# A change to a kernel

A Trainium2 kernel in raw Bass. Each change is traced through the code before it is run; then its result is given, and at the end why.

## The inputs

From the reference program:

~~~python
kernel_name = 'mk_vit_tower_d2_tok_img512_r4_47bc6d'
~~~

The reference program's inputs, by name, type and shape:

~~~text
x: float32 [128, 3, 176, 208]
L0_tok_W: float32 [128, 768]
L0_tok_b: float32 [128]
L0_tok_cls_token: float32 [1, 1, 128]
L0_tok_pos_emb: float32 [1, 144, 1]
L0_attn_ln_w: float32 [128]
L0_attn_ln_b: float32 [128]
L0_attn_in_proj_w: float32 [768, 128]
L0_attn_in_proj_b: float32 [768]
L0_attn_conv_w: float32 [256, 1, 4]
L0_attn_conv_b: float32 [256]
L0_attn_delta_w: float32 [256, 128]
L0_attn_delta_b: float32 [256]
L0_attn_state_mix: float32 [256]
L0_attn_skip_scale: float32 [256]
L0_attn_out_proj_w: float32 [128, 256]
L0_attn_out_proj_b: float32 [128]
L0_ffn_mr_w: float32 [3, 128, 128]
L0_ffn_mr_b: float32 [3, 128]
L0_ffn_mv_w: float32 [3, 128, 128]
L0_ffn_mv_b: float32 [3, 128]
L0_ffn_mv_alpha: float32 [3]
L0_ffn_gate_w: float32 [128, 8]
L0_ffn_gate_b: float32 [8]
L0_ffn_e_w1: float32 [8, 128, 512]
L0_ffn_e_b1: float32 [8, 512]
L0_ffn_e_w2: float32 [8, 512, 128]
L0_ffn_e_b2: float32 [8, 128]
L0_ffn_ln1_g: float32 [128]
L0_ffn_ln1_b: float32 [128]
L0_ffn_ln2_g: float32 [128]
L0_ffn_ln2_b: float32 [128]
L0_ffn_ln3_g: float32 [128]
L0_ffn_ln3_b: float32 [128]
L1_attn_w_qkv: float32 [128, 384]
L1_attn_b_qkv: float32 [384]
L1_attn_w_out: float32 [128, 128]
L1_attn_b_out: float32 [128]
L1_ffn_Wg: float32 [128, 16]
L1_ffn_bg: float32 [16]
L1_ffn_We: float32 [16, 128, 128]
L1_ffn_be: float32 [16, 128]
~~~

## The kernel

This version passes the check below. Parts that the changes do not touch are left out, as marked.

~~~python
from contextlib import ExitStack
import numpy as np
import concourse.bass as bass
from concourse import mybir
F32 = mybir.dt.float32
I32 = mybir.dt.int32
BF16 = mybir.dt.bfloat16
ALU = mybir.AluOpType
ACT = mybir.ActivationFunctionType
AX_X = mybir.AxisListType.X
D = 128
PATCH = 16
# ... lines 13 to 15 left out
NPATCH = GW * GH
S = NPATCH + 1
IMGS = 4
T = IMGS * S
# ... lines 20 to 23 left out
FF = 512
FC = FF // 128
BLK = 512
CB = BLK // 128
HEADS = 8
HD = D // HEADS
WIN = 32
QB = 16
NQB = S // QB
KW = 96
KPAD = 224
NWIN = (NQB + 1) // 2
UB = 4
NU = IMGS * NQB // UB
NI = 2 * IMGS
E2 = 16
EPS = 1e-5
OUT = 1e30
# ... lines 42 to 73 left out
def const_tiles():
    p = np.arange(128)
    same_head = (p[:, None] // HD == p[None, :] // HD)
    band = np.full((128, NQB, KW), OUT, np.float32)
# ... lines 78 to 82 left out
    band = np.concatenate([band, band[:, :UB - 1]], axis=1)
# ... lines 84 to 99 left out
def build(nc, images, a):
    tokens, REGION, NB = sizes(images)
    ITERS = images // (2 * IMGS)
# ... lines 103 to 106 left out
    with ExitStack() as ctx:
        def sem(name):
            return ctx.enter_context(nc.semaphore(name))
        def sems(name):
            return [sem(f"{name}{s}") for s in range(2)]
        def sb(name, shape, dt=F32, where=ctx):
            return where.enter_context(nc.sbuf_tensor(name, shape, dt))
# ... lines 114 to 117 left out
        P = [[ctx.enter_context(nc.psum_tensor(f"psum{s}{k}", [128, 2, 512], F32)) for k in range(2)]
             for s in range(2)]
        def pv(s, k):
            return P[s][k][:, :, 0:T2]
        def two(ap):
            return ap.rearrange("p (g n) -> p g n", g=2)
        def four(ap):
            return ap.rearrange("p (m n) -> p m n", m=IMGS)
# ... lines 126 to 133 left out
        def C(name):
            o, n = cw[name]
            return cst[:, o:o + n]
# ... lines 137 to 139 left out
        def V(name, k=0):
            o, n = COLS[name]
            return col[:, o + k:o + k + 1]
# ... lines 143 to 151 left out
        loaded = sem("loaded")
        prep = sem("prep")
        prep_act = sem("prep_act")
        prep_pe = sem("prep_pe")
        consts_ready = sem("consts_ready")
        centered, squared, variance = sems("centered"), sems("squared"), sems("variance")
        logvar, rstd, normed = sems("logvar"), sems("rstd"), sems("normed")
        held = {"sync": sem("held_sync"), "pool": sem("held_pool")}
# ... lines 160 to 171 left out
        def ln_act_square(act, s, sq, k):
            act.wait_ge(centered[s], k + 1)
            nc.scalar.activation(two(sq), pv(s, 1), ACT.Square).then_inc(squared[s], 1)
        def ln_act_rstd(act, s, r, k, kr):
            act.wait_ge(variance[s], k + 1)
            nc.scalar.activation(two(r), pv(s, 0), ACT.Ln, bias=eps_col[:, 0:1]).then_inc(logvar[s], 1)
            act.wait_ge(logvar[s], kr + 1)
            nc.scalar.activation(r, r, ACT.Exp, scale=-0.5).then_inc(rstd[s], 1)
# ... lines 180 to 216 left out
        x_landed, tok_done, embedded = sems("x_landed"), sems("tok_done"), sems("embedded")
        res_done = sems("res_done")
        unit_done, unit_act = sems("unit_done"), sems("unit_act")
        delta_step = sems("delta_step")
        mix_step = sems("mix_step")
        out_done, h1_ready, h1_stored = sems("out_done"), sems("h1_ready"), sems("h1_stored")
        ffn_step, mr_done = sems("ffn_step"), sems("mr_done")
        mv_done, gelu_done = sems("mv_done"), sems("gelu_done")
        x2_stored, logits_done = sems("x2_stored"), sems("logits_done")
        turned, rows_ready, route_step = sems("turned"), sems("rows_ready"), sems("route_step")
        wexp_done, rank_done, slots_ready, scattered = (sems("wexp_done"), sems("rank_done"), sems("slots_ready"),
                                                        sems("scattered"))
        chosen_new = sem("chosen_new")
# ... lines 230 to 237 left out
        def a_sync(sp):
# ... lines 239 to 255 left out
            for s in range(2):
                sp.wait_ge(h1_stored[s], 16 * ITERS)
                sp.wait_ge(x2_stored[s], 16 * ITERS)
# ... lines 259 to 313 left out
        def a_prep_scalar(act):
            act.wait_ge(loaded, 16 * NLOADS)
            o, _ = COLS["state_mix"]
            nc.scalar.activation(decay[:], col[:, o:o + 2], ACT.Tanh, scale=0.5).then_inc(prep_act, 1)
            act.wait_ge(consts_ready, 1)
            nc.scalar.activation(alpha[:], alpha[:], ACT.Exp).then_inc(prep_act, 1)
# ... lines 320 to 410 left out
                    nc.tensor.matmul(dst, C("before")[0:G, :], picks[s][:], start=True, stop=False)
                    for g in range(NG - 1):
                        nc.tensor.matmul(dst[:, g + 1:NG, :], C("ones")[0:G, 0:G],
                                         picks[s][:, g:g + 1, :].to_broadcast([G, NG - 1 - g, E]),
                                         start=False, stop=False)
                    nc.tensor.matmul(dst, C("ones")[0:G, 0:G], chosen[:].unsqueeze(1).to_broadcast([G, NG, E]),
                                     start=False, stop=True).then_inc(rank_done[s], 1)
        ROUTE = 25
        def a_scalar(act):
# ... lines 420 to 422 left out
            with act.Fori(0, ITERS) as i:
                for s in range(2):
                    ln_act_square(act, s, sq[s][:], LNA * i)
                for s in range(2):
                    act.wait_ge(variance[s], LNA * i + 1)
                    nc.scalar.activation(two(ra[s][:]), pv(s, 0), ACT.Ln, bias=eps_col[:, 0:1]).then_inc(logvar[s], 1)
# ... lines 429 to 431 left out
                    nc.scalar.activation(ra[s][:], ra[s][:], ACT.Exp, scale=-0.5).then_inc(rstd[s], 1)
                    act.wait_ge(logvar[s], RSA * i + 2)
                    nc.scalar.activation(rb[s][:], rb[s][:], ACT.Exp, scale=-0.5).then_inc(rstd[s], 1)
                for u in range(8):
                    for s in range(2):
                        act.wait_ge(unit_done[s], 8 * i + u + 1)
                        half = u not in DRIVE
                        ins = nc.scalar.activation(two(unit[s][u][:]), pv(s, u % 2), ACT.Tanh,
                                                   bias=(in_half if half else in_bias)[:, u:u + 1],
                                                   scale=0.5 if half else 1.0)
                        if u in PROJ:
                            ins = nc.scalar.activation(two(zproj[s][u - PROJ[0]][:]), pv(s, u % 2), ACT.Identity,
                                                       bias=in_bias[:, u:u + 1])
# ... lines 445 to 451 left out
                for k in range(3):
                    for s in range(2):
                        act.wait_ge(mv_done[s], 3 * i + k + 1)
                        nc.scalar.activation(two(view[s][k][:]), pv(s, k % 2), ACT.Gelu_apprx_tanh,
                                             bias=V("mv_b", k)).then_inc(gelu_done[s], 1)
# ... lines 457 to 467 left out
                for s in range(2):
                    act.wait_ge(route_step[s], ROUTE * i + 14)
                    nc.scalar.activation(wexp[s][:], wexp[s][:], ACT.Exp).then_inc(wexp_done[s], 1)
        def a_vector(v):
            a_prep_vector(v)
            with v.Fori(0, ITERS) as i:
# ... lines 474 to 480 left out
                for s in range(2):
                    v.wait_ge(rstd[s], RSA * i + 1)
                    v.tensor_tensor(two(xn1[s][:]), pv(s, 1), two(ra[s][:]), ALU.mult).then_inc(normed[s], 1)
                    v.wait_ge(rstd[s], RSA * i + 2)
                    v.tensor_tensor(two(xn2[s][:]), pv(s, 1), two(rb[s][:]), ALU.mult).then_inc(normed[s], 1)
                for c in range(2):
# ... lines 487 to 509 left out
                    for s in range(2):
                        v.wait_ge(mix_step[s], MIX * (2 * i + c) + 5 + IMGS)
                        v.tensor_tensor(acc[s][c][:], acc[s][c][:], unit[s][DRIVE[c]][:], ALU.add
                                        ).then_inc(mix_step[s], 1)
                    for s in range(2):
                        v.wait_ge(mix_step[s], MIX * (2 * i + c) + 6 + IMGS)
# ... lines 516 to 524 left out
                for s in range(2):
                    v.wait_ge(rstd[s], RSA * i + 3)
                    v.tensor_tensor(two(x0[s][:]), pv(s, 1), two(ra[s][:]), ALU.mult).then_inc(ffn_step[s], 1)
# ... lines 528 to 535 left out
                for s in range(2):
                    v.wait_ge(mr_done[s], i + 1)
                    v.scalar_tensor_tensor(out=two(pre[s][:]), in0=pv(s, 0), scalar=mr_bias[:, 0:1],
                                           in1=two(x0[s][:]), op0=ALU.add, op1=ALU.add).then_inc(ffn_step[s], 1)
# ... lines 540 to 543 left out
                for s in range(2):
                    v.wait_ge(ffn_step[s], FFN * i + 5)
                    v.tensor_scalar(x1[s][:], x1[s][:], V("ln1_b"), None, ALU.add).then_inc(ffn_step[s], 1)
# ... lines 547 to 559 left out
                for s in range(2):
                    v.wait_ge(ffn_step[s], FFN * i + 10)
                    v.tensor_scalar(x2[s][:], x2[s][:], V("ln2_b"), None, ALU.add).then_inc(ffn_step[s], 1)
                a_route(v, i)
        def a_route(v, i):
# ... lines 565 to 567 left out
            done = [[0, 0]]
# ... lines 569 to 619 left out
        def a_pool(pool):
# ... lines 621 to 645 left out
            for s in range(2):
                pool.wait_ge(scattered[s], 16 * 2 * NG * ITERS)
# ... lines 648 to 663 left out
        count_done, table_step, table_ready = sem("count_done"), sem("table_step"), sem("table_ready")
        out_rows_step, zero_filled = sem("out_rows_step"), sem("zero_filled")
        w_landed, r_landed, block_stored = sems("w_landed"), sems("r_landed"), sems("block_stored")
        in_turned, xt_ready, hid_done, hid_ready = (sems("in_turned"), sems("xt_ready"), sems("hid_done"),
                                                    sems("hid_ready"))
        y_done, yt_ready, out_turned, rows_out_ready = (sems("y_done"), sems("yt_ready"), sems("out_turned"),
                                                        sems("rows_out_ready"))
# ... lines 671 to 673 left out
        def b_sync(sp):
            sp.wait_ge(table_ready, 1)
            for s in range(2):
                sp.wait_ge(scattered[s], 16 * 2 * NG * ITERS)
# ... lines 678 to 709 left out
        def b_tensor(pe):
            pe.wait_ge(chosen_new, 2 * ITERS)
            for s in range(2):
                pe.wait_ge(rows_ready[s], 2 * ITERS)
                pe.wait_ge(slots_ready[s], ITERS)
            nc.tensor.matmul(YB[0][:, 0:E], C("ones")[0:G, :], chosen[:], start=True, stop=True).then_inc(count_done, 1)
# ... lines 716 to 762 left out
        def b_scalar(act):
            act.preload_act_table(ACT.Gelu_apprx_tanh)
            with act.Fori(0, NB // 2) as i:
                for s in range(2):
                    for c in range(FC):
# ... lines 768 to 770 left out
                        nc.scalar.activation(hid[s][:, c, :], HB[s][c % 2], ACT.Gelu_apprx_tanh,
                                             bias=w_blk[s][:, FF + FC * D + c:FF + FC * D + c + 1]
                                             ).then_inc(hid_ready[s], 1)
        def b_vector(v):
# ... lines 775 to 783 left out
            chain(v.tensor_tensor(over[:], count[:].unsqueeze(2).to_broadcast([128, E, KMAX]),
                                  R("kblk").unsqueeze(1).to_broadcast([128, E, KMAX]), ALU.is_gt))
            chain(v.tensor_reduce(nblk[:], over[:], AX_X, ALU.add))
            chain(v.tensor_tensor_scan(ends[:], ones_e[:], nblk[:], 0.0, ALU.mult, ALU.add))
            blk = R("blk")[0:1, :]
            chain(v.tensor_tensor(past[:], blk.unsqueeze(2).to_broadcast([1, NB, E]),
                                  ends[0:1, :].unsqueeze(1).to_broadcast([1, NB, E]), ALU.is_ge))
            chain(v.tensor_reduce(blk_e[:], past[:], AX_X, ALU.add))
            chain(v.tensor_tensor(past[:], past[:], nblk[0:1, :].unsqueeze(1).to_broadcast([1, NB, E]), ALU.mult))
            chain(v.tensor_reduce(blk_done[:], past[:], AX_X, ALU.add))
# ... lines 794 to 832 left out
            v.wait_ge(block_stored[1], 16 * (NB // 2 - 1))
            v.tensor_copy(rows_out[1][:].rearrange("p c d -> p (c d)"), TB[1]).then_inc(rows_out_ready[1], 1)
        mem_b.close()
        mem_c = ExitStack()
        def pair_c(name, shape, dt=F32):
# ... lines 838 to 844 stand in the diff
        place, wdiag = pair_c("place", [G, 2 * NG], I32), pair_c("wdiag", [G, 2 * NG, G])
        sqc, rc, prec = pair_c("sqc", [128, T]), pair_c("rc", [128, T]), pair_c("prec", [128, T])
        x3, h2, h3, xm = pair_c("x3", [128, T]), pair_c("h2", [128, T]), pair_c("h3", [128, T]), pair_c("xm", [128, T])
        xpad, kpad = pair_c("xpad", [128, IMGS, KPAD]), pair_c("kpad", [128, IMGS, KPAD])
# ... lines 849 to 860 stand in the diff
                         sb("p16", [NI, E2], F32, mem_c))
        m16, b16, g16, gdiag = (sb("m16", [NI, 1], F32, mem_c), sb("b16", [NI, 1], F32, mem_c),
                                sb("g16", [NI, 1], F32, mem_c), sb("gdiag", [NI, NI], F32, mem_c))
        pick_i = sb("pick_i", [NI, 1], I32, mem_c)
        gate_bc = sb("gate_bc", [128, NI], F32, mem_c)
        wsel = pair_c("wsel", [128, IMGS, D + 1])
        outs = pair_c("outs", [128, T])
        loaded_c, c_ready = sem("loaded_c"), sem("c_ready")
        h_landed, choice_step, gathered = sems("h_landed"), sems("choice_step"), sems("gathered")
        moe_done, trunk_step = sems("moe_done"), sems("trunk_step")
        qk_done, qk_ready = sems("qk_done"), sems("qk_ready")
        val_done, val_ready, qdiag_ready = sems("val_done"), sems("val_ready"), sems("qdiag_ready")
# ... lines 873 to 879 stand in the diff
        last_done, out_step, out_stored = sems("last_done"), sems("out_step"), sems("out_stored")
        LNC = 3
        LN0 = LNA * ITERS
        RS0 = RSA * ITERS
# ... lines 884 to 893 stand in the diff
            trunk(0)
            attention(0, last=False, more=True)
            tail(0)
            trunk(1)
            if ITERS > 2:
                with eng.Fori(1, ITERS - 1) as i:
                    attention(i, last=True, more=True)
                    tail(i)
                    trunk(i + 1)
            attention(ITERS - 1, last=True, more=False)
            tail(ITERS - 1)
        def c_sync(sp):
            for dst, src in ((w_qkv, "w_qkv"), (w_att, "w_att"), (w_g, "w_g")):
# ... lines 907 to 911 left out
            def store(q):
                for s in range(2):
                    hold(sp, out_step[s], (IMGS + 1) * (q + 1))
                    sp.dma_start(a["out"][:, a_range(q, s)], outs[s][:]).then_inc(out_stored[s], 16)
            def attention(i, last, more):
                if more:
# ... lines 918 to 924 left out
            def tail(i):
                hold(sp, pick_step, PICK * i + 6)
                for s in range(2):
                    for m in range(IMGS):
                        n = s * IMGS + m
                        e = sp.value_load(pick_i[n:n + 1, 0:1], min_val=0, max_val=E2 - 1)
                        sp.dma_start(wsel[s][:, m, :], a["w_last"][bass.DynSlice(e * 128, 128), :]
# ... lines 932 to 934 left out
            store(ITERS - 1)
            for s in range(2):
                sp.wait_ge(out_stored[s], 16 * ITERS)
        def c_pool(pool):
# ... lines 939 to 944 left out
            def attention(i, last, more):
                todo = [(s, k) for s in range(2) for k in range(2 * NG)] if more else []
                for u, s in ITEMS:
                    if u == 0:
                        pool.wait_ge(qk_ready[s], 2 * i + 1)
                    if u >= 2:
                        pool.wait_ge(scores_done[s], NU * i + u - 1)
                    pool.tensor_tensor(
                        qdiag[s][u % 2][:],
                        qs[s][:, u * UB * QB:(u + 1) * UB * QB].rearrange("p (b q) -> p b q", b=UB).unsqueeze(2)
# ... lines 955 to 961 stand in the diff
                                hold(pool, moe_done[s2], i + 1)
                            gather(i + 1, s2, k)
                        todo = todo[2:]
                assert not todo
            for s in range(2):
                pool.wait_ge(choice_step[s], 1)
                for k in range(2 * NG):
                    gather(0, s, k)
            c_steps(pool, lambda n: None, attention, lambda i: None)
        def c_tensor(pe):
# ... lines 972 to 977 stand in the diff
                    pe.wait_ge(choice_step[s], 2 * n + 2)
                    if not fresh:
                        pe.wait_ge(logvar[s], RS0 + LNC * n)
                    for g in range(NG):
                        dst = P[s][0][:, g // 3, (g % 3) * G:(g % 3 + 1) * G]
# ... lines 983 to 987 left out
            def trunk(n):
# ... lines 989 to 993 left out
                if not first(n):
                    for s in range(2):
                        pe.wait_ge(tail_step[s], TAIL * n)
                    nc.tensor.matmul(P[0][0][0:NI, 0, 0:E2], means[:], w_g[:], start=True, stop=True
# ... lines 998 to 1001 left out
                for s in range(2):
                    pe.wait_ge(trunk_step[s], TRUNK * n + 3)
                    ln_pe(pe, s, h2[s][:], LN0 + LNC * n + 1)
                for s in range(2):
                    ln_pe_var(pe, s, sqc[s][:], LN0 + LNC * n + 1)
                for k in range(2):
                    for s in range(2):
                        if k == 0:
                            pe.wait_ge(trunk_step[s], TRUNK * n + 4)
                        for g in range(2):
                            last = nc.tensor.matmul(
                                P[s][k][:, g, 0:T2].rearrange("p (m n) -> p m n", m=2), w_qkv[:, k * D:(k + 1) * D],
                                xpad[s][:, 2 * g:2 * g + 2, WIN:WIN + S], start=True, stop=True)
                        last.then_inc(qk_done[s], 1)
                for r in range(NWIN):
                    for s in range(2):
                        if r < 4:
                            pe.wait_ge(qk_ready[s], 2 * n + (1 if r < 2 else 2))
                        else:
                            pe.wait_ge(val_ready[s], NWIN * n + r - 3)
                        for w in range(UB):
                            b = r * UB + w
                            m, j = b // NWIN, b % NWIN
                            last = nc.tensor.matmul(P[s][(r // 2) % 2][0:KW, r % 2, w * D:(w + 1) * D],
                                                    xpad[s][:, m, j * WIN:j * WIN + KW], w_qkv[:, 2 * D:3 * D],
                                                    start=True, stop=True)
# ... lines 1028 to 1038 stand in the diff
                                                four(xm[s][:])[:, m, :], start=True, stop=True)
                    last.then_inc(last_done[s], 1)
# ... lines 1041 to 1097 stand in the diff
                        done = nc.tensor.matmul(P[s][0][:, g, 0:T2], w_att[:], two(att[s][:])[:, g, :],
                                                start=True, stop=True)
                    done.then_inc(proj_done[s], 1)
                for s in range(2):
                    pe.wait_ge(tail_step[s], TAIL * i + 1)
                    ln_pe(pe, s, h3[s][:], LN0 + LNC * i + 2)
                for s in range(2):
                    ln_pe_var(pe, s, sqc[s][:], LN0 + LNC * i + 2)
                if more:
# ... lines 1107 to 1113 left out
            for s in range(2):
                pe.wait_ge(tail_step[s], TAIL * ITERS)
            nc.tensor.matmul(P[0][0][0:NI, 0, 0:E2], means[:], w_g[:], start=True, stop=True).then_inc(router_pe, 1)
            last_layer(ITERS - 1)
        def c_scalar(act):
            act.preload_act_table_set("natural_log_exp_and_others")
            act.wait_ge(c_ready, 1)
            def norm(n, k):
                for s in range(2):
                    ln_act_square(act, s, sqc[s][:], LN0 + LNC * n + k)
                for s in range(2):
                    ln_act_rstd(act, s, rc[s][:], LN0 + LNC * n + k, RS0 + LNC * n + k)
            def trunk_rest(n):
                norm(n, 1)
                for s in range(2):
                    act.wait_ge(qk_done[s], 2 * n + 1)
                    nc.scalar.activation(two(qs[s][:]), pv(s, 0), ACT.Identity, bias=q_neg[:, 0:1],
                                         scale=-float(HD) ** -0.5).then_inc(qk_ready[s], 1)
                for s in range(2):
                    act.wait_ge(qk_done[s], 2 * n + 2)
                    nc.scalar.activation(two_two(kpad[s][:])[:, :, :, WIN:WIN + S], pv4(s, 1), ACT.Identity,
                                         bias=V("k_b")).then_inc(qk_ready[s], 1)
                for r in range(NWIN):
                    for s in range(2):
                        act.wait_ge(val_done[s], NWIN * n + r + 1)
                        nc.scalar.activation(val[s][:, r * UB:(r + 1) * UB, :].rearrange("p w d -> p (w d)"),
                                             P[s][(r // 2) % 2][0:KW, r % 2, :], ACT.Copy).then_inc(val_ready[s], 1)
            def attention(i, last, more):
# ... lines 1142 to 1164 stand in the diff
                act.wait_ge(pick_step, PICK * i + 7)
                nc.scalar.activation(p16[:], l16[:], ACT.Exp, accum_out=g16[:]).then_inc(pick_exp, 1)
            def trunk_and_pick(n):
                for s in range(2):
                    ln_act_square(act, s, sqc[s][:], LN0 + LNC * n)
                if not first(n):
# ... lines 1171 to 1175 left out
            pick(ITERS - 1)
        def c_vector(v):
            v.wait_ge(loaded_c, 16 * 3)
            for s in range(2):
                v.memset(xpad[s][:], 0.0)
                v.memset(kpad[s][:], 0.0)
            v.tensor_copy(band[:], C("band"))
# ... lines 1183 to 1193 stand in the diff
                                    w.unsqueeze(2).to_broadcast([G, 2 * NG, G]), ALU.mult).then_inc(choice_step[s], 1)
            def pre(n):
                for s in range(2):
                    v.wait_ge(moe_done[s], n + 1)
                    v.wait_ge(h_landed[s], 32 * n + 32)
                    v.tensor_tensor(two(prec[s][:]), pv(s, 0), two(x2c[s][:]), ALU.add).then_inc(trunk_step[s], 1)
            def trunk(n):
                for s in range(2):
                    v.wait_ge(rstd[s], RS0 + LNC * n + 1)
                    v.scalar_tensor_tensor(out=two(x3[s][:]), in0=pv(s, 1), scalar=V("ln3_g"), in1=two(rc[s][:]),
                                           op0=ALU.mult, op1=ALU.mult).then_inc(trunk_step[s], 1)
                for s in range(2):
                    v.wait_ge(trunk_step[s], TRUNK * n + 2)
                    v.scalar_tensor_tensor(out=h2[s][:], in0=x3[s][:], scalar=V("ln3_b"), in1=h1c[s][:],
                                           op0=ALU.add, op1=ALU.add).then_inc(trunk_step[s], 1)
                for s in range(2):
                    v.wait_ge(rstd[s], RS0 + LNC * n + 2)
# ... lines 1211 to 1263 stand in the diff
                    v.tensor_tensor(two(xm[s][:]), pv(s, 1), two(rc[s][:]), ALU.mult).then_inc(tail_step[s], 1)
            def router(i):
                for s in range(2):
                    v.wait_ge(tail_step[s], TAIL * i + 2)
                    v.tensor_reduce(means[:, s * IMGS:(s + 1) * IMGS], four(xm[s][:]), AX_X, ALU.add
                                    ).then_inc(tail_step[s], 1)
# ... lines 1270 to 1276 stand in the diff
                    router(n - 1)
# ... lines 1278 to 1284 stand in the diff
                ins.then_inc(pick_step, 1)
                done[0] += 1
            def settle():
                v.wait_ge(pick_step, PICK * i + done[0])
            v.wait_ge(router_pe, 2 * i + 1)
            step(v.scalar_tensor_tensor(out=l16[:], in0=P[0][0][0:NI, 0, 0:E2], scalar=1.0 / S, in1=RR("bg")[0:NI, :],
                                        op0=ALU.mult, op1=ALU.add))
            settle()
            step(v.tensor_reduce(m16[:], l16[:], AX_X, ALU.max))
            settle()
            step(v.scalar_tensor_tensor(out=c16[:], in0=l16[:], scalar=m16[:, 0:1], in1=R("rev16")[0:NI, :],
                                        op0=ALU.is_equal, op1=ALU.mult))
            settle()
            step(v.tensor_reduce(b16[:], c16[:], AX_X, ALU.max))
# ... lines 1299 to 1304 left out
            step(v.reciprocal(g16[:], g16[:]))
            settle()
            step(v.tensor_scalar(gdiag[:], C("ident")[0:NI, 0:NI], g16[:, 0:1], None, ALU.mult))
            assert done[0] == PICK
        mem_c.close()
# ... lines 1310 to 1334 left out
def kernel(**inputs):
# ... lines 1336 to 1339 left out
    steps = images // IMGS
    def chunks(w, n):
        return w.reshape(n, 128)
    x = f["x"].reshape(steps, IMGS, CHANNELS, GW, PATCH, GH, PATCH).transpose(0, 2, 4, 6, 1, 3, 5)
    x = x.reshape(steps, KC, 128, IMGS * NPATCH).transpose(0, 2, 1, 3)
    w_tok = f["L0_tok_W"].reshape(D, PATCH, PATCH, CHANNELS).transpose(3, 1, 2, 0).reshape(KC, 128, D).transpose(1, 0, 2)
    in_w, in_b = f["L0_attn_in_proj_w"].reshape(6, 128, D), f["L0_attn_in_proj_b"].reshape(6, 128)
# ... lines 1347 to 1388 left out
~~~

## The check

Each version is built for the chip and then run in the instruction-level simulator with its race detector on. The run must end, and the outputs must be finite and agree with the reference within bounds. A version can fail by a data race, a semaphore race, a deadlock, NaN or inf, wrong values, a read of memory that it has not written, or a refusal by the build. The simulator fills memory that was never written with NaN and refuses most reads of bytes that still belong to an earlier tile. The race detector takes semaphore waits and drains, with what follows from them, as order. Queue order serves between TensorE's matmuls and transposes, except in the row-tile case below; on another engine it does not order a compute instruction's write after an earlier compute instruction's read, whatever the distance. It also counts as data races, when nothing orders them, two engines on one PSUM bank and 32-partition quadrant, reads included; two matmuls from different row tiles of one tiling mode into one bank and quadrant; and two Pool instructions in which different Q7 cores both read or both write the same 16 partitions, the cores being counted from each operand's start partition. A wait on an engine's compute instruction covers its earlier compute instructions. Most reads of SBUF or PSUM bytes last written under another tensor's name are refused, padding included.

## Change 1, to the kernel above

~~~diff
--- before.py
+++ after.py
@@ -838,7 +838,7 @@
             return pair(name, shape, dt, mem_c)
         w_qkv, w_att, w_g = (sb("w_qkv", [128, 3 * D], F32, mem_c), sb("w_att", [128, D], F32, mem_c),
                              sb("w_g", [128, E2], F32, mem_c))
-        q_neg = sb("q_neg", [128, 1], F32, mem_c)
+        q_neg, att_bias = sb("q_neg", [128, 1], F32, mem_c), sb("att_bias", [128, 1], F32, mem_c)
         band, ident_h = sb("band", [128, cw["band"][1]], BF16, mem_c), sb("ident_h", [128, 128], BF16, mem_c)
         h1c, x2c = pair_c("h1c", [128, T]), pair_c("x2c", [128, T])
         ycho = pair_c("ycho", [G, 2 * NG, D])
@@ -849,12 +849,11 @@
         qs = pair_c("qs", [128, T])
         val = pair_c("val", [KW, IMGS * NWIN, D])
         qdiag = [[sb(f"qdiag{s}{k}", [128, UB, HEADS, QB], F32, mem_c) for k in range(2)] for s in range(2)]
-        ex = pair_c("ex", [128, UB, KW])
-        smin = pair_c("smin", [128, UB])
+        ex = [[sb(f"ex{s}{k}", [128, UB, KW], F32, mem_c) for k in range(2)] for s in range(2)]
+        smin = [[sb(f"smin{s}{k}", [128, UB], F32, mem_c) for k in range(2)] for s in range(2)]
         ssum = [[sb(f"ssum{s}{k}", [128, UB], F32, mem_c) for k in range(2)] for s in range(2)]
-        qsel = pair_c("qsel", [128, UB, QB])
         ex_t = pair_c("ex_t", [KW, UB, 128])
-        own = pair_c("own", [128, UB, 128])
+        own = pair_c("own", [128, UB, HEADS, QB])
         att = pair_c("att", [128, T])
         means = sb("means", [128, NI], F32, mem_c)
         l16, c16, p16 = (sb("l16", [NI, E2], F32, mem_c), sb("c16", [NI, E2], F32, mem_c),
@@ -873,7 +872,8 @@
         scores_done, min_ready, ex_ready = sems("scores_done"), sems("min_ready"), sems("ex_ready")
         soft_step = sems("soft_step")
         ext_done, ext_ready, pv_done, own_ready = sems("ext_done"), sems("ext_ready"), sems("pv_done"), sems("own_ready")
-        heads_done, att_ready, proj_done = sems("heads_done"), sems("att_ready"), sems("proj_done")
+        att_ready, proj_done = sems("att_ready"), sems("proj_done")
+        bias_done = sem("bias_done")
         tail_step, router_pe, pick_step, pick_exp = (sems("tail_step"), sem("router_pe"), sem("pick_step"),
                                                      sem("pick_exp"))
         gate_ready, wsel_landed = sem("gate_ready"), sems("wsel_landed")
@@ -884,10 +884,13 @@
         TRUNK = 4
         TAIL = 3
         SOFT = 2
+        AHEAD = 3
         PICK = 9
         ITEMS = [(u, s) for u in range(NU) for s in range(2)]
         def item(j):
             return ITEMS[j] if 0 <= j < len(ITEMS) else None
+        def score_bank(u, s):
+            return (P[s][0][:, 0, 0:UB * KW], P[s][1][:, 1, 0:UB * KW])[u % 2]
         def first(n):
             return isinstance(n, int) and n == 0
         def c_steps(eng, trunk, attention, tail):
@@ -955,7 +958,7 @@
                         .to_broadcast([128, UB, HEADS, QB]),
                         C("head_rows").unsqueeze(1).unsqueeze(3).to_broadcast([128, UB, HEADS, QB]),
                         ALU.mult).then_inc(qdiag_ready[s], 1)
-                    if u >= 2:
+                    if u >= 3:
                         for s2, k in todo[:2]:
                             if k == 0:
                                 hold(pool, choice_step[s2], 2 * i + 3)
@@ -972,6 +975,7 @@
             pe.wait_ge(c_ready, 1)
             for s in range(2):
                 pe.wait_ge(rows_out_ready[s], NB // 2)
+            nc.tensor.matmul(P[1][1][:, 1, 0:1], w_att[:], V("v_b"), start=True, stop=True).then_inc(bias_done, 1)
             def moe(n, fresh):
                 for s in range(2):
                     pe.wait_ge(gathered[s], 16 * 2 * NG * (n + 1))
@@ -1028,11 +1032,11 @@
                         last.then_inc(val_done[s], 1)
             def last_layer(q):
                 pe.wait_ge(pick_step, PICK * (q + 1))
-                nc.tensor.matmul(P[0][1][:, 0, 0:NI], C("ones")[0:NI, :], gdiag[:], start=True, stop=True
+                nc.tensor.matmul(P[1][1][:, 0, 0:NI], C("ones")[0:NI, :], gdiag[:], start=True, stop=True
                                  ).then_inc(router_pe, 1)
-                for s in (1, 0):
+                for s in range(2):
                     pe.wait_ge(wsel_landed[s], 16 * IMGS * (q + 1))
-                    if s == 0:
+                    if s == 1:
                         pe.wait_ge(gate_ready, q + 1)
                     for m in range(IMGS):
                         last = nc.tensor.matmul(P[s][1][:, m // 2, (m % 2) * S:(m % 2 + 1) * S], wsel[s][:, m, 0:D],
@@ -1041,57 +1045,53 @@
             def attention(i, last, more):
                 def scores(u, s):
                     pe.wait_ge(qdiag_ready[s], NU * i + u + 1)
+                    if u == 1 and last:
+                        pe.wait_ge(out_step[s], (IMGS + 1) * (i - 1) + IMGS)
                     b0 = (u * UB) % NQB
-                    nc.tensor.matmul(P[s][0][:, 0, 0:UB * KW], ident_h[:], band[:, b0 * KW:(b0 + UB) * KW],
-                                     start=True, stop=False)
+                    bank = score_bank(u, s)
+                    nc.tensor.matmul(bank, ident_h[:], band[:, b0 * KW:(b0 + UB) * KW], start=True, stop=False)
                     for b in range(UB):
                         n = u * UB + b
                         m, qb = n // NQB, n % NQB
-                        last = nc.tensor.matmul(P[s][0][:, 0, b * KW:(b + 1) * KW],
+                        done = nc.tensor.matmul(bank[:, b * KW:(b + 1) * KW],
                                                 qdiag[s][u % 2][:, b, :, :].rearrange("p h q -> p (h q)"),
                                                 kpad[s][:, m, WIN * (qb // 2):WIN * (qb // 2) + KW],
                                                 start=False, stop=(b == UB - 1))
-                    last.then_inc(scores_done[s], 1)
+                    done.then_inc(scores_done[s], 1)
                 def turn(u, s):
-                    pe.wait_ge(ex_ready[s], NU * i + u + 1)
+                    pe.wait_ge(soft_step[s], SOFT * (NU * i + u + 1))
                     for b in range(UB):
-                        last = nc.tensor.transpose(P[s][0][0:KW, 1, b * 128:(b + 1) * 128], ex[s][:, b, :],
+                        done = nc.tensor.transpose(P[s][0][0:KW, 1, b * 128:(b + 1) * 128], ex[s][u % 2][:, b, :],
                                                    C("ident"))
-                    last.then_inc(ext_done[s], 1)
+                    done.then_inc(ext_done[s], 1)
                 def values(u, s):
                     pe.wait_ge(ext_ready[s], NU * i + u + 1)
-                    for b in range(UB):
+                    if u:
+                        pe.wait_ge(own_ready[s], NU * i + u)
+                    b = 0
+                    while b < UB:
                         n = u * UB + b
-                        m, qb = n // NQB, n % NQB
-                        last = nc.tensor.matmul(P[s][1][:, 0, b * 128:(b + 1) * 128], ex_t[s][:, b, :],
-                                                val[s][:, m * NWIN + qb // 2, :], start=True, stop=True)
-                    last.then_inc(pv_done[s], 1)
-                def heads(u, s):
-                    pe.wait_ge(own_ready[s], NU * i + u + 1)
-                    pe.wait_ge(soft_step[s], SOFT * (NU * i + u + 1))
-                    if u:
-                        pe.wait_ge(att_ready[s], NU * i + u)
-                    for b in range(UB):
-                        last = nc.tensor.matmul(P[s][1][:, 1, b * QB:(b + 1) * QB], own[s][:, b, :],
-                                                qsel[s][:, b, :], start=True, stop=True)
-                    last.then_inc(heads_done[s], 1)
+                        m, j = n // NQB, n % NQB // 2
+                        c = 2 if b + 1 < UB and n % NQB % 2 == 0 and n % NQB + 1 < NQB else 1
+                        done = nc.tensor.matmul(P[s][1][:, 0, b * 128:(b + c) * 128], val[s][:, m * NWIN + j, :],
+                                                ex_t[s][:, b:b + c, :].rearrange("p b r -> p (b r)"),
+                                                start=True, stop=True)
+                        b += c
+                    done.then_inc(pv_done[s], 1)
                 for s in range(2):
                     pe.wait_ge(val_ready[s], NWIN * (i + 1))
                     scores(0, s)
                 if last:
                     last_layer(i - 1)
-                for j in range(len(ITEMS) + 2):
+                for j in range(2, AHEAD):
+                    scores(*item(j))
+                for j in range(len(ITEMS) + 1):
                     if item(j):
                         turn(*item(j))
-                    if item(j + 2):
-                        scores(*item(j + 2))
+                    if item(j + AHEAD):
+                        scores(*item(j + AHEAD))
                     if item(j - 1):
-                        u, s = item(j - 1)
-                        if u == 0 and last:
-                            pe.wait_ge(out_step[s], (IMGS + 1) * (i - 1) + IMGS)
-                        values(u, s)
-                    if item(j - 2):
-                        heads(*item(j - 2))
+                        values(*item(j - 1))
                 for s in range(2):
                     pe.wait_ge(att_ready[s], NU * (i + 1))
                     for g in range(2):
@@ -1142,23 +1142,18 @@
                 def exps(u, s):
                     act.wait_ge(min_ready[s], NU * i + u + 1)
                     for b in range(UB):
-                        done = nc.scalar.activation(ex[s][:, b, :], P[s][0][:, 0, b * KW:(b + 1) * KW], ACT.Exp,
-                                                    bias=smin[s][:, b:b + 1], scale=-1.0,
+                        done = nc.scalar.activation(ex[s][u % 2][:, b, :], score_bank(u, s)[:, b * KW:(b + 1) * KW],
+                                                    ACT.Exp, bias=smin[s][u % 2][:, b:b + 1], scale=-1.0,
                                                     accum_out=ssum[s][u % 2][:, b:b + 1])
                     done.then_inc(ex_ready[s], 1)
-                for j in range(-2, len(ITEMS) + 2):
+                for j in range(-AHEAD, len(ITEMS)):
                     if item(j):
                         u, s = item(j)
                         act.wait_ge(ext_done[s], NU * i + u + 1)
                         nc.scalar.activation(ex_t[s][:].rearrange("p b r -> p (b r)"), P[s][0][0:KW, 1, :], ACT.Copy
                                              ).then_inc(ext_ready[s], 1)
-                    if item(j + 2):
-                        exps(*item(j + 2))
-                    if item(j - 2):
-                        u, s = item(j - 2)
-                        act.wait_ge(heads_done[s], NU * i + u + 1)
-                        nc.scalar.activation(att[s][:, u * UB * QB:(u + 1) * UB * QB], P[s][1][:, 1, 0:UB * QB],
-                                             ACT.Identity, bias=V("v_b")).then_inc(att_ready[s], 1)
+                    if item(j + AHEAD):
+                        exps(*item(j + AHEAD))
             def tail(i):
                 norm(i, 2)
             def pick(i):
@@ -1183,11 +1178,15 @@
             v.tensor_copy(ident_h[:], C("ident"))
             v.tensor_scalar(q_neg[:], V("q_b"), -float(HD) ** -0.5, None, ALU.mult).then_inc(c_ready, 1)
             v.wait_ge(c_ready, 1)
+            v.wait_ge(bias_done, 1)
+            v.tensor_tensor(att_bias[:], P[1][1][:, 1, 0:1], V("attn_b"), ALU.add).then_inc(c_ready, 1)
+            v.wait_ge(c_ready, 2)
             v.wait_ge(out_rows_step, 1)
-            def choices(n):
+            def row_numbers(n):
                 for s in range(2):
                     v.tensor_copy(place[s][:], out_rows[:, bass.DynSlice(n * 4 * NG + s * 2 * NG, 2 * NG)]
                                   ).then_inc(choice_step[s], 1)
+            def spread_weights(n):
                 for s in range(2):
                     w = weights[:, bass.DynSlice(n * 4 * NG + s * 2 * NG, 2 * NG)]
                     v.tensor_tensor(wdiag[s][:], C("ident")[0:G, 0:G].unsqueeze(1).to_broadcast([G, 2 * NG, G]),
@@ -1211,53 +1210,69 @@
                     v.tensor_tensor(two_two(xpad[s][:])[:, :, :, WIN:WIN + S], pv4(s, 1),
                                     two(rc[s][:]).rearrange("p g (m n) -> p g m n", m=2), ALU.mult
                                     ).then_inc(trunk_step[s], 1)
-            def last_layer(q):
+            def gates(q):
                 v.wait_ge(router_pe, 2 * q + 2)
-                v.tensor_copy(gate_bc[:], P[0][1][:, 0, 0:NI]).then_inc(gate_ready, 1)
+                v.tensor_copy(gate_bc[:], P[1][1][:, 0, 0:NI]).then_inc(gate_ready, 1)
                 v.wait_ge(gate_ready, q + 1)
-                for s in (1, 0):
-                    v.wait_ge(last_done[s], q + 1)
-                    for m in range(IMGS):
-                        v.tensor_scalar(four(outs[s][:])[:, m, :], P[s][1][:, m // 2, (m % 2) * S:(m % 2 + 1) * S],
-                                        wsel[s][:, m, D:D + 1], gate_bc[:, s * IMGS + m:s * IMGS + m + 1],
-                                        ALU.add, ALU.mult).then_inc(out_step[s], 1)
-                for s in (1, 0):
-                    v.wait_ge(out_step[s], (IMGS + 1) * q + IMGS)
-                    v.tensor_tensor(outs[s][:], outs[s][:], h3[s][:], ALU.add).then_inc(out_step[s], 1)
+            def last_layer(q, s):
+                v.wait_ge(last_done[s], q + 1)
+                for m in range(IMGS):
+                    v.tensor_scalar(four(outs[s][:])[:, m, :], P[s][1][:, m // 2, (m % 2) * S:(m % 2 + 1) * S],
+                                    wsel[s][:, m, D:D + 1], gate_bc[:, s * IMGS + m:s * IMGS + m + 1],
+                                    ALU.add, ALU.mult).then_inc(out_step[s], 1)
+            def residual(q, s):
+                v.wait_ge(out_step[s], (IMGS + 1) * q + IMGS)
+                v.tensor_tensor(outs[s][:], outs[s][:], h3[s][:], ALU.add).then_inc(out_step[s], 1)
             def attention(i, last, more):
                 def minimum(u, s):
                     v.wait_ge(scores_done[s], NU * i + u + 1)
-                    v.tensor_reduce(smin[s][:], P[s][0][:, 0, 0:UB * KW].rearrange("p (b k) -> p b k", b=UB), AX_X,
+                    v.tensor_reduce(smin[s][u % 2][:], score_bank(u, s).rearrange("p (b k) -> p b k", b=UB), AX_X,
                                     ALU.min).then_inc(min_ready[s], 1)
+                def norm(u, s):
+                    sums, w = ssum[s][u % 2], ex[s][u % 2]
+                    v.wait_ge(ex_ready[s], NU * i + u + 1)
+                    v.reciprocal(sums[:], sums[:]).then_inc(soft_step[s], 1)
+                    v.wait_ge(soft_step[s], SOFT * (NU * i + u) + 1)
+                    v.tensor_tensor(w[:], w[:], sums[:].unsqueeze(2).to_broadcast([128, UB, KW]), ALU.mult
+                                    ).then_inc(soft_step[s], 1)
+                def own_head(u, s):
+                    v.wait_ge(pv_done[s], NU * i + u + 1)
+                    v.tensor_tensor(own[s][:], P[s][1][:, 0, :].rearrange("p (b h q) -> p b h q", b=UB, h=HEADS),
+                                    C("head_rows").unsqueeze(1).unsqueeze(3).to_broadcast([128, UB, HEADS, QB]),
+                                    ALU.mult).then_inc(own_ready[s], 1)
+                    v.wait_ge(own_ready[s], NU * i + u + 1)
+                    v.tensor_reduce(att[s][:, u * UB * QB:(u + 1) * UB * QB].rearrange("p (b q) -> p b q", b=UB),
+                                    own[s][:].rearrange("p b h q -> p b q h"), AX_X, ALU.add
+                                    ).then_inc(att_ready[s], 1)
                 minimum(0, 0)
                 minimum(0, 1)
                 if last:
-                    last_layer(i - 1)
+                    gates(i - 1)
+                    last_layer(i - 1, 0)
+                norm(0, 0)
+                if last:
+                    last_layer(i - 1, 1)
+                for j in range(2, AHEAD):
+                    minimum(*item(j))
+                for j in range(1, AHEAD - 1):
+                    norm(*item(j))
                 for j in range(len(ITEMS) + 1):
-                    if item(j + 2):
-                        minimum(*item(j + 2))
+                    if item(j + AHEAD):
+                        minimum(*item(j + AHEAD))
+                    if item(j + AHEAD - 1):
+                        norm(*item(j + AHEAD - 1))
                     if item(j - 1):
-                        u, s = item(j - 1)
-                        k = NU * i + u
-                        sums = ssum[s][u % 2]
-                        v.wait_ge(ex_ready[s], k + 1)
-                        v.reciprocal(sums[:], sums[:]).then_inc(soft_step[s], 1)
-                        v.wait_ge(soft_step[s], SOFT * k + 1)
-                        if u:
-                            v.wait_ge(heads_done[s], k)
-                        v.tensor_tensor(qsel[s][:], C("query").unsqueeze(1).to_broadcast([128, UB, QB]),
-                                        sums[:].unsqueeze(2).to_broadcast([128, UB, QB]), ALU.mult
-                                        ).then_inc(soft_step[s], 1)
-                        v.wait_ge(pv_done[s], k + 1)
-                        v.tensor_tensor(own[s][:], P[s][1][:, 0, :].rearrange("p (b r) -> p b r", b=UB),
-                                        C("head_block").unsqueeze(1).to_broadcast([128, UB, 128]), ALU.mult
-                                        ).then_inc(own_ready[s], 1)
-                    if j == 2 and more:
-                        choices(i + 1)
+                        own_head(*item(j - 1))
+                    if j in (3, 5) and last:
+                        residual(i - 1, j // 2 - 1)
+                    if j == 1 and more:
+                        row_numbers(i + 1)
+                    if j == 7 and more:
+                        spread_weights(i + 1)
             def tail(i):
                 for s in range(2):
                     v.wait_ge(proj_done[s], i + 1)
-                    v.scalar_tensor_tensor(out=two(h3[s][:]), in0=pv(s, 0), scalar=V("attn_b"), in1=two(h2[s][:]),
+                    v.scalar_tensor_tensor(out=two(h3[s][:]), in0=pv(s, 0), scalar=att_bias[:, 0:1], in1=two(h2[s][:]),
                                            op0=ALU.add, op1=ALU.add).then_inc(tail_step[s], 1)
                 for s in range(2):
                     v.wait_ge(rstd[s], RS0 + LNC * i + 3)
@@ -1270,7 +1285,8 @@
                 c_pick(v, i)
             def trunk_and_router(n):
                 if first(n):
-                    choices(0)
+                    row_numbers(0)
+                    spread_weights(0)
                     pre(0)
                 else:
                     pre(n)
@@ -1278,7 +1294,11 @@
                 trunk(n)
             c_steps(v, trunk_and_router, attention, tail)
             router(ITERS - 1)
-            last_layer(ITERS - 1)
+            gates(ITERS - 1)
+            for s in range(2):
+                last_layer(ITERS - 1, s)
+            for s in range(2):
+                residual(ITERS - 1, s)
         def c_pick(v, i):
             done = [0]
             def step(ins):
~~~

### Trace

**Step 1. Hunks in order.**
- Allocations: `att_bias` [128,1] is added. `ex` and `smin` become double-buffered per s, `qsel` goes, and `own` becomes [128,UB,HEADS,QB].
- Semaphores: `heads_done` goes and `bias_done` comes.
- Helpers: `AHEAD = 3`. `score_bank` picks P[s][0] bank 0 for even u, P[s][1] bank 1 for odd u.
- Pool: gathers start at `u >= 3`.
- PE: a bias matmul goes into P[1][1] bank 1. The gate matmul moves to P[1][1] bank 0, and last_layer runs s = 0 then 1. `scores`, `turn` and `values` change; `heads` goes.
- ACT: exps run three items ahead; the att copy goes.
- Vector: `att_bias`, split `choices`, split last layer, `norm`, `own_head`, and the tail scalar.

**Step 2. Sizes.** T = 4·S, and the qs slice u·64 needs S = 16·NQB. KPAD = 224 with `j * WIN + KW` gives NWIN = 5 at most. S = NPATCH+1 with S = 144 or 160; the value is left out. The G layout `(g % 3) * G` fills T2, so NG = 6. NQB = 9 (NPATCH = 143) gives NU = 9 and 18 items; NQB = 10 gives 20.

**Step 3. Is `assert not todo` still met?** `todo` holds 2·12 = 24 entries. With NU = 9, u = 3..8 for two s values is 12 items, two entries each: 24. It empties exactly.

**Step 4. Can Pool block at its hold?** At item 6, (3,0), it holds `choice_step` at 2i+3. Vector's `row_numbers(i + 1)` comes at j = 1, after minimum(item 4), norm(item 3) and own_head(item 0). PE needs qdiag of items up to 4, which Pool has already queued. The first increment of choices(i+1) gives 2i+3 and `spread_weights` at j = 7 gives 2i+4, as moe expects. Old `place` and `wdiag` were read before `moe_done`, on which vector waited in `pre`.

**Step 5. Bias.** PE waits `c_ready` 1 and `rows_out_ready`, so w_att and col are in place and phase b's banks are drained as far as the printed lines show. Vector waits `bias_done`, reads P[1][1] with one PSUM input, writes `att_bias`, and waits `c_ready` 2. There is no cycle: PE needs only value 1. PE's next write to P[1][1] is the layer norm of trunk(0), fed by prec[1]. Its `trunk_step` increment comes after the bias read on the same vector queue, and a wait covers earlier instructions. Algebraically, weights are normalised before the value product, so each head's sum is 1 and w_att.T·v_b plus attn_b replaces the old per-head add exactly.

**Step 6. Score banks.** scores(item J) overwrites what item J-4 left. It is issued after turn(J-3), hence after turn(J-4), which waited on `soft_step`, after `ex_ready`, after the exps and the minimum. Trip J = 4: turn(0) ran at j = 0 and scores(4) at j = 1. The last trip, J = 17, follows turn(14). For u = 0 and 1, earlier contents are value copies by ACT, closed by `val_ready` NWIN·(i+1). With last set, last_layer filled both banks of P[s][1]. scores(1,s) waits `out_step` 5(i-1)+4, the fourth tensor_scalar. The name `last` there is attention's parameter, since the loop variable is now `done`.

**Step 7. ex, ssum, smin.** exps(J) waits `min_ready`, behind scores(J), behind turn(J-4), the last reader of that ex slot. The norm's reads of ssum lie behind the same turn. smin slot: minimum(J) waits scores(J), which transitively covers exps(J-4). Across i the parity may repeat (u = 8, then 0), but the projection and the tail stand between.

**Step 8. Transposes and ex_t.** turn(J) has no `ext_ready` wait of its own. Does it overwrite P[s][0] bank 1 under ACT's copy? values(J-2) ran in PE iteration J-1 and waited `ext_ready` of J-2. ACT's write of ex_t waits `ext_done(J)`, behind values(J-2) on PE.

**Step 9. Values and own.** Output [128, c·128] = val.T·ex_t, K = 96, at most 256 columns. Pairing for u = 0: b = 0, c = 2, j = 0; b = 2, c = 2, j = 1. For u = 2 with NQB = 9: n = 8 has qb = 8, c = 1; n = 9, qb = 0, c = 2; n = 11, qb = 2, c = 1 because b+1 = 4. Right windows. Column r = h·16+q, matching `(b h q)`, and the mask keeps the head that owns row d. values(u) waits `own_ready` NU·i+u, so own_head(u-1) has read. For u = 0 with last, the `out_step` waits at items 2 and 3 precede values(0,s). The reduce over h writes [128,4,16] into att.

**Step 10. Vector write after its own read.** own[s] is rewritten one unit later. For (u+1,0), the `own_ready[1]` wait of (u,1) lies after reduce(u,0). For the final item 17, own_head(16) waits its own multiply, after reduce(15). h3 read by residual is rewritten in tail after many such waits. gate_bc likewise. att against the previous projection: vector waited `proj_done`.

**Step 11. Gate and last layer.** The gate matmul in P[1][1] bank 0 follows `val_ready`, or at the end `tail_step` TAIL·ITERS. PE waits `gate_ready` before s = 1 writes that bank; s = 0 uses P[0][1]. residual: 3//2-1 = 0, 5//2-1 = 1. out_step reaches 5(q+1) as the store expects. What holds an outs rewrite behind the older store is in left-out sync lines.

**Step 12. Cycle search.** With last: PE does scores 0 and 1, then last_layer, then scores(2) needing vector last_layer(0). Vector has minima 0 and 1, gates and last_layer(0) first, then norm(0,0) on exps(0), last_layer(1), minimum(2). turn(0) needs norm(0,0); scores(3) needs last_layer(1), already past. Steady state: own_head(j-1) needs PE's values in iteration j. That needs turn(j), from norm(j), done at vector iteration j-2. norm(j+2) needs exps(j+2), issued after ext copy j-1. No loop.

**Step 13. Build.** Four-dimensional vector operands already occur in the xpad multiply. Scores use 384 of 512 columns. SBUF grows about 2.5 KiB; the total cannot be formed because earlier pools are left out.

**Step 14. Forecast.** No fault was found. The riskiest new access is scores for odd u in P[s][1] bank 1, which last_layer also fills; `pe.wait_ge(out_step[s], (IMGS + 1) * (i - 1) + IMGS)` closes it. What remains is the left-out sync lines and the space total. A pass is expected.

Verdict before the run: it passes the check (chance of passing: 84 in 100).

### Result

The version passed the check.

## Why change 1 passed

A near version deadlocked:

~~~text
DeadlockException: Deadlock detected!
simulate(): machine quiescent with 64 timeline(s) still parked — deadlock:
  core 0 I-1149: parked on SemWait { wait: SyncWait { sync_type: semaphore, id: 199, ant_name: Some("choice_step0"), wait_mode: sem_ge_imm, wait_value: Some(3), wait_reg: None }, receive_overhead_ns: 8 }
  core 0 I-1742: parked on SemWait { wait: SyncWait { sync_type: semaphore, id: 220, ant_name: Some("min_ready1"), wait_mode: sem_ge_imm, wait_value: Some(3), wait_reg: None }, receive_overhead_ns: 8 }
[cut]
~~~

From that version to this one:

~~~diff
--- before.py
+++ after.py
@@ -959,5 +959,5 @@
                         C("head_rows").unsqueeze(1).unsqueeze(3).to_broadcast([128, UB, HEADS, QB]),
                         ALU.mult).then_inc(qdiag_ready[s], 1)
-                    if u >= 2:
+                    if u >= 3:
                         for s2, k in todo[:2]:
                             if k == 0:
@@ -1183,8 +1183,9 @@
             v.wait_ge(c_ready, 2)
             v.wait_ge(out_rows_step, 1)
-            def choices(n):
+            def row_numbers(n):
                 for s in range(2):
                     v.tensor_copy(place[s][:], out_rows[:, bass.DynSlice(n * 4 * NG + s * 2 * NG, 2 * NG)]
                                   ).then_inc(choice_step[s], 1)
+            def spread_weights(n):
                 for s in range(2):
                     w = weights[:, bass.DynSlice(n * 4 * NG + s * 2 * NG, 2 * NG)]
@@ -1265,6 +1266,8 @@
                     if j in (3, 5) and last:
                         residual(i - 1, j // 2 - 1)
-                    if j == 4 and more:
-                        choices(i + 1)
+                    if j == 1 and more:
+                        row_numbers(i + 1)
+                    if j == 7 and more:
+                        spread_weights(i + 1)
             def tail(i):
                 for s in range(2):
@@ -1283,5 +1286,6 @@
             def trunk_and_router(n):
                 if first(n):
-                    choices(0)
+                    row_numbers(0)
+                    spread_weights(0)
                     pre(0)
                 else:
~~~

The easiest place to break is Pool's `hold(pool, choice_step[s2], 2 * i + 3)`. Pool waits there in order, before building any further `qdiag`. Whatever raises `choice_step` must therefore need only score items that Pool has already fed.

Here the first hold follows the qdiag of item 6, (3,0). Vector runs `row_numbers(i + 1)` at `j == 1`, after minimum(item 4), norm(item 3) and own_head(item 0), all of which need at most item 4's qdiag. The `j` placement keeps this right.

In the near version Pool holds after item 4's qdiag, while `choices(i + 1)` stands at `j == 4`, behind minimum(item 7). Item 5, (2,1), is never fed. The message matches: `choice_step0` at 3 is the hold with i = 0. `min_ready1` at 3 is NU·0+2+1, the exps of (2,1), whose minimum lacks its scores. The message names no engine, so Pool and the scalar engine are likely.

By the code, `u >= 3` alone would still block with `j == 4` (not run): minimum(7) needs item 7's qdiag and Pool would stop after item 6. The deciding rule comes from the code's in-order waits, and the message agrees.

On a chip. No chip run of this version is shown, and a pass in the simulator leaves that open.

The trace in hindsight. Step 4 decided it: the hold sits at item 6 and the increment at `j = 1` needs items up to 4 only. Recounted, its value 2i+3 holds, and so do step 3's 24 entries over 12 items. Steps 2 and 3 infer S and NG from printed slices. Step 5 (phase b's banks), step 11 (outs rewrite against the store) and step 13 (space) lean on left-out lines. The pass settles that the build found space and that the check saw no race on the outs store.

To carry over. When an in-order queue gains a wait between the items it feeds to a pipeline, count how many items it has fed at that wait and how many the signalling engine needs before its increment, look-ahead included.
